# A change to a kernel

A Trainium2 kernel in raw Bass. Each change is traced through the code before it is run; then its result is given, and at the end why.

## The inputs

From the reference program:

~~~python
kernel_name = 'mk_flamingo_gated_d2_seqx_r8_4b876e'
~~~

The reference program's inputs, by name, type and shape:

~~~text
x: float32 [16, 128, 128]
ctx_1024: float32 [16, 77, 128]
g_xattn: float32 [2]
g_ffn: float32 [2]
L0_xattn_W: float32 [128, 128]
L0_xattn_b: float32 [128]
L0_ffn_input_ids: int32 [2, 64]
L0_ffn_gate_w: float32 [16, 128]
L0_ffn_gate_b: float32 [16]
L0_ffn_w13: float32 [16, 128, 128]
L0_ffn_w2: float32 [16, 128, 64]
L0_ffn_w13_s: float32 [128, 128]
L0_ffn_w2_s: float32 [128, 64]
L1_xattn_Wq: float32 [128, 128]
L1_xattn_bq: float32 [128]
L1_xattn_Wk: float32 [128, 128]
L1_xattn_bk: float32 [128]
L1_xattn_Wv: float32 [128, 128]
L1_xattn_bv: float32 [128]
L1_xattn_Wo: float32 [128, 128]
L1_xattn_bo: float32 [128]
L1_ffn_router_w: float32 [8, 128]
L1_ffn_up_proj: float32 [8, 128, 256]
L1_ffn_down_proj: float32 [8, 128, 128]
~~~

## The kernel

This version passes the check below. Parts that the changes do not touch are left out, as marked.

~~~python
from contextlib import ExitStack
import concourse.bass as bass
from concourse import mybir
F32 = mybir.dt.float32
F32R = mybir.dt.float32r
ALU = mybir.AluOpType
ACT = mybir.ActivationFunctionType
AX = mybir.AxisListType.X
P = 128
NB = 16
S = 77
GB = 4
NG = NB // GB
GT = GB * P
GS = GB * S
NH, HD = 16, 8
HG = 4
NHG = NH // HG
HK = NH * S
NU = 2
UH = NH // NU
UK = UH * S
HV = HD + 1
CU = -(-UK // P)
NC = NU * CU
EPS = 1e-5
START = 1
RING = 4
WARM = 12
LOW = -1e30
GONE = -3e30
QSCALE = float(HD) ** -0.5
def chunk_rows(c):
    return min(P, UK - c % CU * P)
def chunk_col(c):
    return c // CU * UK + c % CU * P
def chunk_head(c):
    return c % CU * P // S
def chunk_heads(c):
    return (c % CU * P + chunk_rows(c) - 1) // S + 1 - chunk_head(c)
def value_pieces():
    out = []
    for h in range(NH):
        k = 0
        while k < S:
            at = h % UH * S + k
            n = min(S - k, P - at % P)
            out.append((h, h // UH * CU + at // P, at % P, k, n))
            k += n
    return out
class Moe:
    def __init__(self, name, phase, experts, topk, units, shared, scale, x_base, lo_base, route_base):
        self.name, self.phase, self.E, self.K = name, phase, experts, topk
        self.units, self.shared, self.scale = units, shared, scale
        self.W = experts + 8 - topk
        self.x_base, self.lo_base, self.route_base = x_base, lo_base, route_base
def flamingo(nc, x, ctxT, ctx, w0, w4, gate_router, w13, w2, up, down, consts, out, comb_rows):
    with ExitStack() as stack:
        at = [16512]
        def sb(name, shape, dt=F32, offset=None):
            size = 4
            for n in shape[1:]:
                size *= n
            if offset is None:
                offset = at[0]
                at[0] += -(-size // 32) * 32
            place[name] = offset
            return nc.alloc_sbuf_tensor_at(name, shape, dt, offset=offset)
        place = {}
        def psum(name, shape=(P, 512)):
            return stack.enter_context(nc.psum_tensor(name, list(shape), F32))
        def sem(name):
            return stack.enter_context(nc.semaphore(name))
        X = sb("X", [P, NB * P])
# ... lines 75 to 77 left out
        KT = sb("KT", [P, 2, 2, HG * S], F32R)
        qq = sb("qq", [P, 2, 2, GT], F32R)
        VS = sb("VS", [P, NC, 3, NB, HV])
        VX = sb("VX", [P, 2, NC, P])
        WBH = sb("WBH", [P, 17 * P], F32R)
        WBL = sb("WBL", [P, 17 * P], F32R)
        UPH = sb("UPH", [P, 8 * 2 * P], F32R)
        UPL = sb("UPL", [P, 8 * 2 * P], F32R)
# ... lines 86 to 89 left out
        PX = sb("PX", [P, 2, HK], F32, place["sg"])
        CN = sb("CN", [P, NB, P])
        cT = sb("cT", [P, NB * S])
        downw = sb("downw", [P, 8, P])
        MT = sb("MT", [P, NB * S + 48])
# ... lines 95 to 97 left out
        CR = sb("CR", [P, RING, GT], F32, place["CN"])
        CB = sb("CB", [P, 4 * P + 28])
        I, B0 = CB[:, 0:P], CB[:, P:2 * P]
# ... lines 101 to 105 left out
        WX = W4[:, 1:4, :]
        WXo = sb("WXo", [P, P])
        WQH = sb("WQH", [P, P], F32R)
        WQL = sb("WQL", [P, P], F32R)
        W0 = sb("W0", [P, P])
        graw = sb("graw", [P, 24])
        GW = sb("GW", [P, 48], F32R)
        kk = sb("kk", [P, 2, NB * S], F32R)
        kh, kl = kk[:, 0, :], kk[:, 1, :]
        PA = sb("PA", [P, GS], F32, place["sg"] + 3 * 1280)
# ... lines 116 to 150 left out
        S4 = psum("S4", (P, 4 * 512))
        bank = [S4[:, i * 512:(i + 1) * 512] for i in range(4)] + [psum("bank4")]
        Ybank = psum("Ybank", (P, 2 * 512))
        Tb = psum("Tb")
        bO9 = [Ybank[:, GT + u * P:GT + (u + 1) * P] for u in range(NU)]
        bOT, bWo = Tb[:, 0:P], Tb[:, P:2 * P]
        bV = [bank[2], bank[3], bank[2], bank[3]]
        bK = [Ybank[:, 0:GT], Ybank[:, GT:2 * GT], bank[4], Ybank[:, GT:2 * GT]]
        Gb, Ub, Eb = bank[0:2], bank[2:4], bank[4]
        in_id, in_ctx, in_small, in_w, in_w0, in_gw = map(sem, (
            "in_id", "in_ctx", "in_small", "in_w", "in_w0", "in_gw"))
# ... lines 162 to 168 left out
        statsA, aggrA, varA, powA, rstdA_rdy = map(sem, ("statsA", "aggrA", "varA", "powA", "rstdA_rdy"))
        stats, aggr, var_rdy, rstd_rdy, xn_rdy, xnT, xh_rdy, xl_rdy, x_done = map(sem, (
            "stats", "aggr", "var_rdy", "rstd_rdy", "xn_rdy", "xnT", "xh_rdy", "xl_rdy", "x_done"))
        a_sc, a_max, a_exp, a_ptr, a_ptc, a_rec, a_r, a_pv = map(sem, (
            "a_sc", "a_max", "a_exp", "a_ptr", "a_ptc", "a_rec", "a_r", "a_pv"))
# ... lines 174 to 181 left out
        q_mm, q_h, q_l, bo_add = map(sem, ("q_mm", "q_h", "q_l", "bo_add"))
        c_sc, c_mx, c_sub, c_exp, c_tr, c_ev, c_pv, c_rs, c_norm, c_ot, c_otc, c_wo, c_fin = map(sem, (
            "c_sc", "c_mx", "c_sub", "c_exp", "c_tr", "c_ev", "c_pv", "c_rs", "c_norm", "c_ot", "c_otc", "c_wo",
            "c_fin"))
        vx_zero = sem("vx_zero")
# ... lines 187 to 209 left out
        def wait_apart(eng, semaphore, value):
            eng.wait_ge(semaphore, value)
            eng.sem_inc(passed[eng], 1)
        def slot(g):
            return (g % 2) * GT
        def used(g, k):
            return not (isinstance(g, int) and g == 0 and k < 2)
        pieces = value_pieces()
        block = stack.enter_context(nc.Block())
        @block.sync
        def _(sp):
            def load_x(g):
                sp.dma_start(X[:, g * GT:(g + 1) * GT], x[:, g * GT:(g + 1) * GT]).then_inc(in_x[g], 16)
            def load_cT(half):
                cols = slice(half * 2 * GS, (half + 1) * 2 * GS)
                sp.dma_start(cT[:, cols], ctxT[:, cols]).then_inc(in_ct[half], 16)
# ... lines 226 to 266 left out
            for g in range(NG):
                sp.wait_ge(x_done, START + mD.x_base + g + 1)
                sp.dma_start(out[:, g * GT:(g + 1) * GT], X[:, g * GT:(g + 1) * GT]).then_inc(stored, 16)
            sp.wait_ge(stored, 16 * NG)
        @block.gpsimd
        def _(pool):
# ... lines 273 to 280 left out
            def inv_std(n):
                pool.wait_ge(var_rdy, n)
                nc.gpsimd.tensor_tensor(rstd[:], ve[:], mhalf[:], ALU.pow).then_inc(rstd_rdy, 1)
            def inv_stdA(n):
                par = n % 2
                pool.wait_ge(varA, n)
                if n > 2:
                    pool.wait_ge(xn_rdy, n - 2)
                nc.gpsimd.tensor_tensor(rstdA[:, par], veA[:, par], mhalf[:], ALU.pow).then_inc(powA, 1)
                wait_apart(pool, powA, n)
                nc.gpsimd.tensor_tensor(shiftA[:, par], lessA[:, par], rstdA[:, par], ALU.mult).then_inc(rstdA_rdy, 1)
            def expand_keys(n, par, first=False):
                if not first:
                    pool.wait_ge(c_sc, n - 1)
                keys = kk[:, :, bass.ds(n * S, S)].bitcast(F32).unsqueeze(2).to_broadcast([P, 2, HG, S])
                heads = mask4.unsqueeze(1).unsqueeze(3).to_broadcast([P, 2, HG, S])
                nc.gpsimd.tensor_tensor(KT[:, par].rearrange("p a (h k) -> p a h k", h=HG), keys, heads,
                                        ALU.mult).then_inc(ks_done, 1)
            def split_w13(n):
                part = slice(n * GT, min(17 * P, (n + 1) * GT))
                nc.gpsimd.tensor_copy(WBH[:, part], w13raw[:, part]).then_inc(w_split, 1)
                wait_apart(pool, w_split, 2 * n + 1)
                nc.gpsimd.tensor_tensor(WBL[:, part], w13raw[:, part], WBH[:, part].bitcast(F32),
                                        ALU.subtract).then_inc(w_split, 1)
# ... lines 305 to 323 left out
            def split_up(n):
                part = bass.ds(n * 512, 512)
                nc.gpsimd.tensor_copy(UPH[:, part], upraw[:, part]).then_inc(up_split, 1)
                wait_apart(pool, up_split, 2 * n + 1)
                nc.gpsimd.tensor_tensor(UPL[:, part], upraw[:, part], UPH[:, part].bitcast(F32),
                                        ALU.subtract).then_inc(up_split, 1)
            def add_bo(g):
                wait_apart(pool, xn_rdy, 2 * NG + g + 1)
                xg = X[:, bass.ds(g * GT, GT)].rearrange("p (b d) -> p b d", b=GB)
                nc.gpsimd.tensor_tensor(xg, xg, tgbo.unsqueeze(1).to_broadcast([P, GB, P]),
                                        ALU.add).then_inc(bo_add, 1)
# ... lines 335 to 343 left out
            def place_values(n, par, first=False):
                if not first:
                    wait_apart(pool, c_pv, START + n - 1)
                src = VS[:, :, :, bass.ds(n, 1), :].rearrange("p (u j) i a d -> p u j i (a d)", u=NU)
# ... lines 348 to 352 left out
                i.then_inc(vx_rdy, 1)
            def c_body(g, last):
                for t in range(GB):
                    if not (last and t >= GB - 2):
                        expand_keys(GB * g + t + 2, t % 2)
                    if not (last and t == GB - 1):
                        place_values(GB * g + t + 1, (t + 1) % 2)
                    if t == 0:
                        add_bo(g)
                    if t == 2 and not last:
                        inv_std(2 * NG + 3 + g)
                        norm_apply(2 * NG + 3 + g, (g + 2) % NG)
# ... lines 365 to 384 left out
        def _(pe):
# ... lines 386 to 388 left out
            def setup_scores(g):
                pe.wait_ge(in_ct[g // 2], 16)
                mm(bank[g][:, 0:GS], W0[:], cT[:, g * GS:(g + 1) * GS], start=True, stop=True).then_inc(su_mm, 1)
            def setup_values(g):
                for t in range(GB):
                    b = g * GB + t
                    i = mm(bV[g][0:S, t * P:(t + 1) * P], cT[:, b * S:(b + 1) * S], W4[:, 2, :], start=True, stop=True)
                i.then_inc(v_mm, 1)
            def setup_keys(g):
                mm(bK[g][:, 0:GS], W4[:, 1, :], cT[:, g * GS:(g + 1) * GS], start=True, stop=True).then_inc(k_mm, 1)
            def norm_T(n):
                pe.wait_ge(xn_rdy, n)
                for t in range(GB):
                    i = tr(Tb[:, t * P:(t + 1) * P], xn[:, t * P:(t + 1) * P], I)
                i.then_inc(xnT, 1)
            bT, bO = bank[1], bank[4]
            def a_turn(n):
                if n > 1:
                    pe.wait_ge(xh_rdy, n - 1)
                norm_T(n)
            def a_scores(g):
                pe.wait_ge(su_a, g + 1)
                pe.wait_ge(xh_rdy, g + 1)
                if g >= 2:
                    pe.wait_ge(a_exp, g - 1)
                mm(Ybank[:, slot(g):slot(g) + GS], B0, cT[:, g * GS:(g + 1) * GS], start=True, stop=False,
                   skip_group_check=True)
                for t in range(GB):
                    i = mm(Ybank[:, slot(g) + t * S:slot(g) + (t + 1) * S], xf[:, g % 2, t * P:(t + 1) * P],
                           MT[:, g * GS + t * S:g * GS + (t + 1) * S], start=False, stop=t == GB - 1,
                           skip_group_check=True)
                i.then_inc(a_sc, 1)
            def a_probs_T(g):
                pe.wait_ge(a_exp, g + 1)
                pe.wait_ge(a_ptc, START + g)
                for t in range(GB):
                    i = tr(bT[0:S, t * P:(t + 1) * P], PA[:, t * S:(t + 1) * S], I)
                i.then_inc(a_ptr, 1)
            def a_mix(g):
                pe.wait_ge(a_ptc, START + g + 1)
                pe.wait_ge(x_done, START + g)
                for t in range(GB):
                    i = mm(bO[:, t * P:(t + 1) * P], ptA[:, t * P:(t + 1) * P], CN[0:S, g * GB + t, :],
                           start=True, stop=True)
                i.then_inc(a_pv, 1)
            pe.wait_ge(built, 1)
            for n in range(WARM):
                mm(bank[4][:], qq[:, 0, 0, 0:P], qq[:, 0, 1, :], start=True, stop=True)
            pe.wait_ge(in_w0, 16)
            setup_scores(0)
# ... lines 439 to 451 left out
            def split3(dst, w, col, xs, inc):
                for n, (wp, xp) in enumerate(((w[0], xh), (w[0], xl), (w[1], xh))):
                    i = mm(dst, wp[:, col:col + P], xp[:, bass.ds(xs, GT)], start=n == 0, stop=n == 2)
                i.then_inc(inc, 1)
            def m_gate(m, g, k):
                split3(Gb[k % 2][:], (m.wh, m.wl), m.gcol(k), slot(g), m.g_done)
            def m_linear(m, g, k):
                split3(Ub[k % 2][:], (m.wh, m.wl), m.ucol(k), slot(g), m.u_done)
            def m_up(m, g, k, ring=True):
                if ring:
                    pe.wait_ge(m.t2, m.units * g + k - 1)
                if k == 0:
                    pe.wait_ge(xl_rdy, m.lo_base + g + 1)
                m_gate(m, g, k)
                m_linear(m, g, k)
            def m_down(m, g, k):
                wait_apart(pe, m.h_done, START + m.units * g + k + 1)
                if k == 0:
                    pe.wait_ge(m.y_cp, START + g - 1)
                mm(Ybank[:, bass.ds(slot(g), GT)], m.wd[:, k, :], hb[:, k % 2, :], start=k == 0,
                   stop=k == m.units - 1, skip_group_check=True).then_inc(m.dn, 1)
            def shared_down(g):
                pe.wait_ge(w2s_lo, 1)
                wait_apart(pe, sh_lo, g + 1)
                for n in range(2):
                    mm(Ybank[:, bass.ds(slot(g), GT)], W2S[:, n, :], hst[:], start=False, stop=False,
                       skip_group_check=True)
            def m_turn(m, g, to):
                pe.wait_ge(m.y_cp, START + g + 1)
                pe.wait_ge(x_done, START + m.x_base + g)
                for t in range(GB):
                    i = tr(to[:, t * P:(t + 1) * P], ysb[:, t * P:(t + 1) * P], I)
                i.then_inc(m.y_tr, 1)
            def m_logits(m, g):
                pe.wait_ge(gw_hi, 2)
                pe.wait_ge(xl_rdy, m.lo_base + g + 1)
                for t in range(GB):
                    at, own = slot(g) + t * P, 2 * m.E * t
                    mm(Tb[:, own:own + 2 * m.E], xh[:, at:at + P], GW[:, m.gw:m.gw + 2 * m.E], start=True, stop=False)
                    i = mm(Tb[:, own:own + m.E], xl[:, at:at + P], GW[:, m.gw:m.gw + m.E], start=False, stop=True)
                i.then_inc(route["mm"], 1)
            def m_route_T(m, g):
                pe.wait_ge(route["comb"], m.route_base + g + 1)
                tr(Tb[0:GB * m.E, 0:P], m.comb[:].rearrange("p t e -> p (t e)"), I).then_inc(route["tr"], 1)
            def m_body(m, g, nxt, then=None, ahead=None):
                more = nxt is not None and nxt[1] is m
                route_next = nxt is not None and nxt[1] is not None
                for k in range(m.units):
                    if k + 2 < m.units:
                        m_up(m, g, k + 2)
                    elif more:
                        m_up(m, g + 1, k + 2 - m.units)
                    if k == 0 and m.shared:
                        pe.wait_ge(x_done, START + m.x_base + g - 1)
                        split3(Eb[:], (m.wh, m.wl), 2 * m.units * P, slot(g), sh_up)
                    if k == 0 and nxt is not None:
                        pe.wait_ge(route["rdy"], m.route_base + g + 1)
                        norm_T(nxt[0])
                    if k == 1 and route_next:
                        m_logits(nxt[1], nxt[2])
                    if k == 5 and route_next:
                        m_route_T(nxt[1], nxt[2])
                    if ahead:
                        ahead(k)
                    m_down(m, g, k)
                    if k == 3 and m.shared:
                        shared_down(g)
                    if k == 1 and m.shared:
                        pe.wait_ge(sh_hid, g + 1)
                    if k == 1 and used(g, 0):
                        m_turn(m, g - 1, Eb)
                    if then:
                        then(k)
            a_probs_T(0)
            a_turn(3)
            a_mix(0)
            setup_values(1)
            a_scores(2)
            a_probs_T(1)
            a_turn(4)
            a_mix(1)
            pe.wait_ge(v_done, 1)
            setup_values(2)
            a_scores(3)
            pe.wait_ge(wo_rdy, 1)
            mm(bank[0][:, 0:P], bvc, WXo[:], start=True, stop=True).then_inc(bv_mm, 1)
            a_probs_T(2)
            a_turn(5)
            a_mix(2)
            pe.wait_ge(v_done, 2)
            setup_values(3)
            m_logits(mB, 0)
            a_probs_T(3)
            setup_keys(0)
            a_mix(3)
            setup_keys(1)
            m_route_T(mB, 0)
            pe.wait_ge(w_split, 10)
            pe.wait_ge(bo_rdy, 1)
            pe.wait_ge(v_done, 3)
            m = mB
            m_up(m, 0, 0, ring=False)
            pe.wait_ge(x_done, START + NG)
            setup_keys(2)
            pe.wait_ge(v_done, NG)
            pe.wait_ge(a_ptc, START + NG)
            m_up(m, 0, 1, ring=False)
            pe.wait_ge(k_l, 2)
            setup_keys(3)
            pe.wait_ge(k_l, 3)
            m_body(m, 0, (NG + 2, m, 1))
            pe.wait_ge(k_l, NG)
            for g in range(1, NG - 1):
                m_body(m, g, (NG + g + 2, m, g + 1))
            bP = [bank[4], Ybank[:, 0:GT], bank[4]]
            def c_query(g):
                pe.wait_ge(wq_lo, 1)
                pe.wait_ge(xl_rdy, NG + g + 1)
                for n, (wp, xp) in enumerate(((WQH, xh), (WQH, xl), (WQL, xh))):
                    i = mm(Tb[:], wp[:], xp[:, bass.ds(slot(g), GT)], start=n == 0, stop=n == 2)
                i.then_inc(q_mm, 1)
            def c_scores(g, t):
                n = GB * g + t
                if t == 0:
                    pe.wait_ge(q_l, g + 1)
                pe.wait_ge(ks_done, n + 1)
                if n:
                    pe.wait_ge(c_sub, START + NU * n)
                for a, b in ((0, 0), (0, 1), (1, 0), (1, 1)):
                    for s in range(NHG):
                        rows = slice(32 * s, 32 * (s + 1))
                        i = mm(bank[s][:, 0:HG * S], qq[rows, g % 2, a, t * P:(t + 1) * P], KT[rows, t % 2, b, :],
                               start=a + b == 0, stop=a + b == 2)
                i.then_inc(c_sc, 1)
            def c_transpose(g, t, r):
                n = GB * g + t
                pe.wait_ge(c_exp, NU * n + (1 if r == 0 else 2))
                pe.wait_ge(c_ev, START + 3 * n + (1 if r == 2 else 0))
                for c in range(4 * r, min(NC, 4 * r + 4)):
                    w = chunk_rows(c)
                    i = tr(bP[r][0:w, c % 4 * P:c % 4 * P + P], PX[:, t % 2, chunk_col(c):chunk_col(c) + w], I)
                i.then_inc(c_tr, 1)
            def c_mix(g, t, first, u):
                n = GB * g + t
                if u == 0:
                    pe.wait_ge(c_norm, START + n)
                    if first:
                        pe.wait_ge(mB.y_cp, START + NG)
                    pe.wait_ge(vx_rdy, n + 1)
                    pe.wait_ge(c_ev, START + 3 * n + 3)
                for c in range(u * CU, (u + 1) * CU):
                    w = chunk_rows(c)
                    i = mm(bO9[u], pt[0:w, t % 2, c * P:(c + 1) * P], VX[0:w, t % 2, c, :],
                           start=c % CU == 0, stop=c % CU == CU - 1)
                if u == NU - 1:
                    i.then_inc(c_pv, 1)
            def c_turn(g, t):
                n = GB * g + t
                pe.wait_ge(c_norm, START + n + 1)
                pe.wait_ge(c_fin, START + n)
                tr(bOT, On[:].rearrange("p h d -> p (h d)"), I).then_inc(c_ot, 1)
            def c_project(g, t):
                n = GB * g + t
                pe.wait_ge(c_otc, START + n + 1)
                mm(bWo, OTs[:], WXo[:], start=True, stop=True).then_inc(c_wo, 1)
            def c_body(g, last):
                for t in range(GB):
                    n = GB * g + t
                    if n + 1 < NB:
                        c_scores(*divmod(n + 1, GB))
                    c_transpose(g, t, 0)
                    if t == 1:
                        pe.wait_ge(xl_rdy, NG + g + 2)
                    if t == 2 and not last:
                        pe.wait_ge(q_l, g + 2)
                    if t == 2 and last:
                        pe.wait_ge(route["vals"], mD.route_base + 1)
                    if n >= 2:
                        c_turn(*divmod(n - 2, GB))
                    c_transpose(g, t, 1)
                    c_transpose(g, t, 2)
                    if n >= 2:
                        c_project(*divmod(n - 2, GB))
                    if n:
                        c_mix(*divmod(n - 1, GB), n == 1, 0)
                    if n >= 2 and (t < 2 or last and t == GB - 1):
                        pe.wait_ge(c_fin, START + n - 1)
                    if t == 0:
                        pe.wait_ge(x_done, START + 2 * NG)
                        norm_T(2 * NG + 2 + g)
                    if t == 1 and last:
                        m_logits(mD, 0)
                    if t == 1 and not last:
                        c_query(g + 1)
                    if t == GB - 1 and last:
                        m_route_T(mD, 0)
                    if n:
                        c_mix(*divmod(n - 1, GB), n == 1, 1)
            def c_ahead(k):
                if k == 3:
                    c_query(0)
            def c_begin(k):
                if k == mB.units - 1:
                    pe.wait_ge(mB.t2, NG * mB.units)
                    c_scores(0, 0)
            m_body(mB, NG - 1, (2 * NG + 1, None, 0), c_ahead, c_begin)
            m_turn(mB, NG - 1, Tb)
            pe.wait_ge(wo_rdy, 1)
            for g in range(NG - 1):
                c_body(g, False)
            c_body(NG - 1, True)
            pe.wait_ge(up_split, 8)
            pe.wait_ge(in_up, 96)
            pe.wait_ge(c_sub, START + NU * NB)
            m_gate(mD, 0, 0)
            m_linear(mD, 0, 0)
            pe.wait_ge(route["rdy"], mD.route_base + 1)
            c_turn(NG - 1, GB - 2)
            for u in range(NU):
                c_mix(NG - 1, GB - 1, False, u)
            c_project(NG - 1, GB - 2)
            m_gate(mD, 0, 1)
            m_linear(mD, 0, 1)
            c_turn(NG - 1, GB - 1)
            c_project(NG - 1, GB - 1)
            m = mD
            m_body(m, 0, (3 * NG + 2, m, 1))
            for g in range(1, NG - 1):
                m_body(m, g, (3 * NG + g + 2, m, g + 1))
            m_body(m, NG - 1, None)
            m_turn(m, NG - 1, Eb)
        @block.scalar
        def _(act):
            A = nc.scalar.activation
            for s in (a_ptc, c_ev, c_otc, mB.y_cp, mD.y_cp):
                act.sem_inc(s, START)
            act.dma_start(CB[:, 0:2 * P], consts[:, 0:2 * P]).then_inc(in_id, 16)
            act.dma_start(W0[:], w0).then_inc(in_w0, 16)
            act.dma_start(CB[:, 2 * P:], consts[:, 2 * P:]).then_inc(in_small, 16)
            act.dma_start(graw[:], gate_router).then_inc(in_gw, 16)
            def score_weights(g):
                act.wait_ge(su_mm, g + 1)
                A(MT[:, g * GS:(g + 1) * GS], bank[g][:, 0:GS], ACT.Copy).then_inc(su_a, 1)
            act.wait_ge(in_small, 16)
            A(tg, tg, ACT.Tanh).then_inc(tg_rdy, 1)
            A(cols[:, 1:2], cols[:, 1:2], ACT.Copy, scale=QSCALE).then_inc(tg_rdy, 1)
            score_weights(0)
            score_weights(1)
            def norm_hi(n, dst):
                act.wait_ge(xnT, n)
                A(dst, Tb[:], ACT.Copy).then_inc(xh_rdy, 1)
            def norm_apply(n, g):
                par = n % 2
                act.wait_ge(rstdA_rdy, n)
                act.wait_ge(xnT, n - 1)
                for t in range(GB):
                    i = A(xn[:, t * P:(t + 1) * P], X[:, g * GT + t * P:g * GT + (t + 1) * P], ACT.Identity,
                          bias=shiftA[:, par, t:t + 1], scale=rstdA[:, par, t:t + 1])
                i.then_inc(xn_rdy, 1)
            def a_exps(g):
                act.wait_ge(a_max, g + 1)
                act.wait_ge(a_ptr, START + g)
                for t in range(GB):
                    i = A(PA[:, t * S:(t + 1) * S], Ybank[:, slot(g) + t * S:slot(g) + (t + 1) * S], ACT.Exp,
                          bias=amax[:, t:t + 1], accum_out=asum[:, g % 2, 0, t:t + 1])
                i.then_inc(a_exp, 1)
            def a_probs(g):
                act.wait_ge(a_ptr, START + g + 1)
                act.wait_ge(a_pv, START + g)
                A(ptA[:], bank[1][0:S, :], ACT.Copy).then_inc(a_ptc, 1)
            def keys_hi(g):
                act.wait_ge(k_mm, g + 1)
                A(kh[:, g * GS:(g + 1) * GS], bK[g][:, 0:GS], ACT.Identity, bias=cols[:, 2:3]).then_inc(k_h, 1)
            def m_silu(m, g, k):
                act.wait_ge(m.g_done, m.units * g + k + 1)
                if used(g, k):
                    act.wait_ge(m.h_done, START + m.units * g + k - 1)
                A(sg[:, k % 2, :], Gb[k % 2][:], ACT.Silu).then_inc(m.s_done, 1)
            def m_route_act(m, g):
                if m is mB:
                    act.wait_ge(route["add"], g + 1)
                    A(score[:], lgt[:], ACT.Tanh, scale=0.5).then_inc(route["act"], 1)
            def m_route_tanh(m, g):
                if m is mD:
                    act.wait_ge(route["z"], g + 1)
                    A(score[:, :, 0:8], lgt[:, :, 0:8], ACT.Tanh, scale=0.5).then_inc(route["tanh"], 1)
            def m_route_copy(m, g, first=False):
                act.wait_ge(route["tr"], m.route_base + g + 1)
                if not first:
                    act.wait_ge(rows_out, 16 * (m.route_base + g))
                A(ct[0:GB * m.E, :], Tb[0:GB * m.E, 0:P], ACT.Copy).then_inc(route["rdy"], 1)
            def m_y_copy(m, g):
                act.wait_ge(m.dn, START + m.units * (g + 1))
                act.wait_ge(m.y_tr, START + g)
                A(ysb[:], Ybank[:, bass.ds(slot(g), GT)], ACT.Identity, scale=tg[:, m.tg:m.tg + 1]).then_inc(m.y_cp, 1)
            def m_body(m, g, nxt, then=None, begun=0):
                for k in range(m.units):
                    if k >= begun:
                        m_silu(m, g, k)
                    if then:
                        then(k)
                    if k == 1 and used(g, 0):
                        m_y_copy(m, g - 1)
                    if k == 2 and m.shared:
                        act.wait_ge(sh_up, g + 1)
                        if used(g, 0):
                            act.wait_ge(sh_lo, g)
                        A(hs[:], Eb[64:P, :], ACT.Silu).then_inc(sh_silu, 1)
                    if k == 3 and m.shared:
                        act.wait_ge(sh_hid, g + 1)
                        if used(g, 0):
                            act.wait_ge(m.dn, START + m.units * (g - 1) + 5)
                        A(hst[0:64, :], hs[:], ACT.Copy).then_inc(sh_hi, 1)
                    if nxt is not None and k == 2:
                        norm_hi(nxt[0], xh[:, bass.ds(slot(nxt[2]), GT)])
                    if nxt is not None and nxt[1] is not None and k == 3:
                        m_route_act(nxt[1], nxt[2])
                    if nxt is not None and nxt[1] is not None and k == m.units - 3:
                        m_route_tanh(nxt[1], nxt[2])
                    if nxt is not None and nxt[1] is not None and k == m.units - 2:
                        m_route_copy(nxt[1], nxt[2])
            norm_hi(1, xf[:, 0])
            score_weights(2)
            score_weights(3)
            act.wait_ge(in_w, 16)
            A(WQH[:], W4[:, 0, :], ACT.Copy, scale=QSCALE).then_inc(su_a, 1)
            norm_hi(2, xf[:, 1])
            a_exps(0)
            norm_apply(3, 2)
            a_probs(0)
            norm_hi(3, xf[:, 0])
            a_exps(1)
            norm_apply(4, 3)
            a_probs(1)
            norm_hi(4, xf[:, 1])
            a_exps(2)
            norm_apply(5, 0)
            a_probs(2)
            norm_hi(5, xh[:, 0:GT])
            a_exps(3)
            m_route_act(mB, 0)
            a_probs(3)
            keys_hi(0)
            keys_hi(1)
            m_route_copy(mB, 0, first=True)
            m = mB
            m_silu(m, 0, 0)
            keys_hi(2)
            m_silu(m, 0, 1)
            keys_hi(3)
            def place_values(g, k):
                n = m.units * g + k - 4
                if n == 0:
                    act.wait_ge(v_done, NG)
                    act.wait_ge(vs_zero, 1)
                if 0 <= n < len(pieces):
                    h, c, row, key, rows = pieces[n]
                    act.dma_start(VS[row:row + rows, c, h % UH - chunk_head(c)], Vn[key:key + rows, h]).then_inc(in_vs, 16)
            m_body(m, 0, (NG + 2, m, 1), lambda k: place_values(0, k), begun=2)
            for g in range(1, NG - 1):
                m_body(m, g, (NG + g + 2, m, g + 1), lambda k: place_values(g, k))
            def c_query(g):
                act.wait_ge(q_mm, g + 1)
                A(qq[:, g % 2, 0, :], Tb[:], ACT.Identity, bias=cols[:, 1:2]).then_inc(q_h, 1)
            def c_exps(g, t, u):
                n = GB * g + t
                act.wait_ge(c_sub, START + NU * n + u + 1)
                p = PX[:, t % 2, u * UK:(u + 1) * UK]
                A(p, p, ACT.Exp).then_inc(c_exp, 1)
            bPa = [bank[4], Ybank[:, 0:GT], bank[4]]
            def c_copy(g, t, r, first=False):
                n = GB * g + t
                act.wait_ge(c_tr, START + 3 * n + r + 1)
                if not (first and t == 0):
                    act.wait_ge(c_pv, START + n - 1)
                w = min(NC, 4 * r + 4) * P - 4 * r * P
                A(pt[:, t % 2, 4 * r * P:4 * r * P + w], bPa[r][:, 0:w], ACT.Copy).then_inc(c_ev, 1)
            def c_turned(g, t):
                n = GB * g + t
                act.wait_ge(c_ot, START + n + 1)
                act.wait_ge(c_wo, START + n)
                A(OTs[:], bOT, ACT.Copy).then_inc(c_otc, 1)
            def c_body(g, last):
                for t in range(GB):
                    n = GB * g + t
                    c_copy(g, t, 0, n == 0)
                    if n >= 2:
                        c_turned(*divmod(n - 2, GB))
                    if t == GB - 1 and last:
                        m_route_tanh(mD, 0)
                    c_copy(g, t, 1, n == 0)
                    c_copy(g, t, 2, n == 0)
                    if n + 1 < NB:
                        c_exps(*divmod(n + 1, GB), 0)
                    if t == 0:
                        norm_hi(2 * NG + 2 + g, xh[:, slot(g + 1):slot(g + 1) + GT])
                    if t == 1 and not last:
                        c_query(g + 1)
                    if t == GB - 1 and last:
                        m_route_copy(mD, 0)
                    if n + 1 < NB:
                        c_exps(*divmod(n + 1, GB), 1)
            def c_ahead(k):
                place_values(NG - 1, k)
                if k == 4:
                    c_query(0)
            m_body(m, NG - 1, (2 * NG + 1, None, 0), c_ahead)
            m_y_copy(m, NG - 1)
            for u in range(NU):
                c_exps(0, 0, u)
            for g in range(NG - 1):
                c_body(g, False)
            c_body(NG - 1, True)
            m_silu(mD, 0, 0)
            c_turned(NG - 1, GB - 2)
            m_silu(mD, 0, 1)
            c_turned(NG - 1, GB - 1)
            m = mD
            m_body(m, 0, (3 * NG + 2, m, 1), begun=2)
            with act.Fori(1, NG - 1) as g:
                m_body(m, g, (3 * NG + g + 2, m, g + 1))
            m_body(m, NG - 1, None)
            m_y_copy(m, NG - 1)
        @block.vector
        def _(dve):
            V = nc.vector
            for s in (stats, aggr, var_rdy):
                dve.sem_inc(s, NG + 1)
            dve.wait_ge(built, 1)
            for s in (x_done, mB.h_done, mD.h_done, c_sub, c_norm, c_fin):
                dve.sem_inc(s, START)
            def xt(g, t):
                return X[:, bass.ds(g * GT + t * P, P)]
            def norm_stats(n, g):
                for t in range(GB):
                    i = V.bn_stats(st[:, t, :], xt(g, t))
                i.then_inc(stats, 1)
                wait_apart(dve, stats, n)
                for t in range(GB):
                    i = V.bn_aggr(mv[:, t, :], st[:, t, :])
                i.then_inc(aggr, 1)
                dve.wait_ge(aggr, n)
                V.tensor_scalar(ve[:], mv[:, :, 1], EPS, None, ALU.add).then_inc(var_rdy, 1)
            def norm_apply(n, g, first=False):
                dve.wait_ge(rstd_rdy, n)
                if not first:
                    dve.wait_ge(xnT, n - 1)
                for t in range(GB):
                    i = V.tensor_scalar(xn[:, t * P:(t + 1) * P], xt(g, t), mv[:, t, 0:1], rstd[:, t:t + 1],
                                        ALU.subtract, ALU.mult)
                i.then_inc(xn_rdy, 1)
            def norm_lo(n, g):
                dve.wait_ge(xh_rdy, n)
                V.tensor_tensor(xl[:, bass.ds(slot(g), GT)], Tb[:], xh[:, bass.ds(slot(g), GT)].bitcast(F32),
                                ALU.subtract).then_inc(xl_rdy, 1)
            def norm_statsA(n, g):
                par = n % 2
                if n > 2:
                    dve.wait_ge(xn_rdy, n - 2)
                for t in range(GB):
                    i = V.bn_stats(st[:, t, :], xt(g, t))
                i.then_inc(statsA, 1)
                wait_apart(dve, statsA, n)
                for t in range(GB):
                    i = V.bn_aggr(mvA[:, par, t, :], st[:, t, :])
# ... lines 917 to 931 left out
            def a_maxima(g):
                dve.wait_ge(a_sc, g + 1)
                sc = Ybank[:, slot(g):slot(g) + GS].rearrange("p (t k) -> p t k", t=GB)
                V.tensor_reduce(amax[:], sc, AX, ALU.max, negate=True).then_inc(a_max, 1)
            def a_share(g):
                own = asum[:, g % 2]
                dve.wait_ge(a_exp, g + 1)
                V.reciprocal(own[:, 1, :], own[:, 0, :]).then_inc(a_rec, 1)
                wait_apart(dve, a_rec, g + 1)
                V.tensor_scalar(own[:, 2, :], own[:, 1, :], tg[:, 0:1], None, ALU.mult).then_inc(a_r, 1)
            def a_update(g):
                dve.wait_ge(a_r, g + 1)
                dve.wait_ge(a_pv, START + g + 1)
                for t in range(GB):
                    i = V.scalar_tensor_tensor(out=xt(g, t), in0=bank[4][:, t * P:(t + 1) * P],
                                               scalar=asum[:, g % 2, 2, t:t + 1], in1=xt(g, t), op0=ALU.mult,
                                               op1=ALU.add)
                i.then_inc(x_done, 1)
            def values(g):
                dve.wait_ge(v_mm, g + 1)
                V.tensor_copy(Vn[0:S, :, g * GB:(g + 1) * GB, 0:HD].rearrange("p h b d -> p b h d"),
                              bV[g][0:S, :].rearrange("p (b h d) -> p b h d", b=GB, h=NH)).then_inc(v_done, 1)
            def keys_lo(g):
                own = slice(g * GS, (g + 1) * GS)
                dve.wait_ge(k_h, g + 1)
                V.scalar_tensor_tensor(out=kl[:, own], in0=bK[g][:, 0:GS], scalar=cols[:, 2:3], in1=kh[:, own].bitcast(F32),
                                       op0=ALU.add, op1=ALU.subtract).then_inc(k_l, 1)
            def route_add(m, g):
                n = m.route_base + g + 1
                dve.wait_ge(route["mm"], n)
                lg = Tb[:, 0:GB * 2 * m.E].rearrange("p (t u e) -> p t e u", t=GB, u=2)
                if m is mB:
                    V.tensor_reduce(lgt[:], lg, AX, ALU.add).then_inc(route["add"], 1)
                else:
                    V.tensor_reduce(m.vals[:, :, 0:m.E], lg, AX, ALU.add).then_inc(route["vals"], 1)
            def route_vals(m, g):
                if m is mB:
                    dve.wait_ge(route["act"], g + 1)
                    V.tensor_scalar(score[:], score[:], 0.5, 0.5, ALU.mult, ALU.add).then_inc(route["score"], 1)
                    dve.wait_ge(route["score"], g + 1)
                    V.tensor_tensor(m.vals[:, :, 0:m.E], score[:], gbr.unsqueeze(1).to_broadcast([P, GB, 16]),
                                    ALU.add).then_inc(route["vals"], 1)
            def route_top(m, g):
                n = m.route_base + g + 1
                wait_apart(dve, route["vals"], n)
                for t in range(GB):
                    i = V.max(top[:, t, :], m.vals[:, t, :])
                i.then_inc(route["top"], 1)
            def route_pick(m, g):
                n = m.route_base + g + 1
                dve.wait_ge(route["top"], n)
                if m is mD:
                    V.reduce_sum(rsm[:, 0, :], top[:, :, 0:2], AX).then_inc(route["pair"], 1)
                V.tensor_copy(m.keep[:, :, 0:m.K], top[:, :, 0:m.K]).then_inc(route["keep"], 1)
                if m is mD:
                    dve.wait_ge(route["pair"], g + 1)
                    V.scalar_tensor_tensor(out=lgt[:, :, 0:8], in0=m.vals[:, :, 0:8], scalar=2.0,
                                           in1=rsm[:, 0, :].unsqueeze(2).to_broadcast([P, GB, 8]),
                                           op0=ALU.mult, op1=ALU.subtract).then_inc(route["z"], 1)
                wait_apart(dve, route["keep"], n)
                for t in range(GB):
                    i = V.match_replace(m.rep[:, t, :], m.keep[:, t, :], m.vals[:, t, :], GONE)
                i.then_inc(route["rep"], 1)
            def route_weights(m, g):
                n = m.route_base + g + 1
                E = m.E
                dve.wait_ge(route["rep"], n)
                V.tensor_tensor(m.comb[:], m.rep[:, :, 0:E], m.vals[:, :, 0:E], ALU.is_lt).then_inc(route["msk"], 1)
                if m is mD:
                    dve.wait_ge(route["tanh"], g + 1)
                    V.tensor_scalar(score[:, :, 0:E], score[:, :, 0:E], 0.5, 0.5, ALU.mult,
                                    ALU.add).then_inc(route["score"], 1)
                    dve.wait_ge(route["msk"], n)
                    dve.wait_ge(route["score"], n)
                    V.tensor_tensor(m.comb[:], m.comb[:], score[:, :, 0:E], ALU.mult).then_inc(route["comb"], 1)
                    return
                dve.wait_ge(route["msk"], n)
                V.tensor_tensor(m.comb[:], m.comb[:], score[:, :, 0:E], ALU.mult).then_inc(route["w"], 1)
                dve.wait_ge(route["w"], n)
                V.reduce_sum(rsm[:, 0, :], m.comb[:], AX).then_inc(route["sum"], 1)
                dve.wait_ge(route["sum"], n)
                V.reciprocal(rsm[:, 1, :], rsm[:, 0, :]).then_inc(route["rec"], 1)
                dve.wait_ge(route["rec"], n)
                V.scalar_tensor_tensor(out=m.comb[:], in0=m.comb[:], scalar=m.scale,
                                       in1=rsm[:, 1, :].unsqueeze(2).to_broadcast([P, GB, E]),
                                       op0=ALU.mult, op1=ALU.mult).then_inc(route["comb"], 1)
            def m_gated(m, g, k):
                dve.wait_ge(m.s_done, m.units * g + k + 1)
                dve.wait_ge(m.u_done, m.units * g + k + 1)
                V.tensor_tensor(sg[:, k % 2, :], sg[:, k % 2, :], Ub[k % 2][:], ALU.mult).then_inc(m.t2, 1)
            def m_weighted(m, g, k):
                dve.wait_ge(m.t2, m.units * g + k + 1)
                dve.wait_ge(ring_in[k % RING], 16 * m.per * (2 * g + k // RING) + m.ring_in0 + 16 * m.per)
                if used(g, k):
                    dve.wait_ge(m.dn, START + m.units * g + k - 1)
                V.tensor_tensor(hb[:, k % 2, :], sg[:, k % 2, :], CR[:, k % RING, :], ALU.mult).then_inc(m.h_done, 1)
            def m_update(m, g, src):
                dve.wait_ge(m.y_tr, START + g + 1)
                xg = X[:, bass.ds(g * GT, GT)]
                V.tensor_tensor(xg, src[:], xg, ALU.add).then_inc(x_done, 1)
            def m_body(m, g, nxt, then=None, stats_of=None, apply_next=True, begun=0, weighted=0):
                for k in range(m.units):
                    if k >= begun:
                        m_gated(m, g, k)
                    if k >= weighted:
                        m_weighted(m, g, k)
                    if then:
                        then(k)
                    if k == 1 and m.shared:
                        dve.wait_ge(sh_silu, g + 1)
                        V.tensor_tensor(hs[:], hs[:], Eb[0:64, :], ALU.mult).then_inc(sh_hid, 1)
                    if k == 2 and m.shared:
                        dve.wait_ge(sh_hi, g + 1)
                        V.tensor_tensor(hst[64:P, :], hs[:], hst[0:64, :].bitcast(F32), ALU.subtract).then_inc(sh_lo, 1)
                    if k == 2 and used(g, 0):
                        m_update(m, g - 1, Eb)
                    if nxt is None:
                        continue
                    n, nm, ng = nxt
                    if k == 1:
                        norm_lo(n, ng)
                    if nm is not None and k == 2:
                        route_add(nm, ng)
                    if nm is not None and k == 3:
                        route_vals(nm, ng)
                        route_top(nm, ng)
                    if nm is not None and k == 4:
                        route_pick(nm, ng)
                    if nm is not None and k == 5:
                        route_weights(nm, ng)
                    if stats_of is not None and k == (m.units - 2 if nm is not None else m.units - 5):
                        norm_stats(n + 1, stats_of)
                    if stats_of is not None and apply_next and k == m.units - 1:
                        norm_apply(n + 1, stats_of)
                if then:
                    then(m.units)
# ... lines 1068 to 1094 left out
            a_update(0)
            dve.wait_ge(x_done, START + 1)
            norm_statsA(5, 0)
            values(1)
# ... lines 1099 to 1104 left out
            dve.wait_ge(bv_mm, 1)
            V.scalar_tensor_tensor(out=tgbo, in0=tgbo, scalar=tg[:, 1:2], in1=bank[0][:, 0:P], op0=ALU.mult,
                                   op1=ALU.add).then_inc(bo_rdy, 1)
            norm_lo(NG + 1, 0)
# ... lines 1109 to 1116 left out
            a_update(3)
            norm_stats(NG + 2, 1)
            keys_lo(0)
            keys_lo(1)
            m = mB
            m_gated(m, 0, 0)
            keys_lo(2)
            norm_apply(NG + 2, 1)
            m_gated(m, 0, 1)
            def b_first(k):
                if k == 1:
                    keys_lo(3)
                if k == 5:
                    dve.wait_ge(su_a, NG + 1)
                    V.scalar_tensor_tensor(out=WQL[:], in0=W4[:, 0, :], scalar=QSCALE, in1=WQH[:].bitcast(F32),
                                           op0=ALU.mult, op1=ALU.subtract).then_inc(wq_lo, 1)
            m_body(m, 0, (NG + 2, m, 1), b_first, stats_of=2, begun=2)
            with dve.Fori(1, NG - 1) as g:
                m_body(m, g, (NG + g + 2, m, g + 1), stats_of=(g + 2) % NG)
            def c_query_low(g):
                dve.wait_ge(q_h, g + 1)
                V.scalar_tensor_tensor(out=qq[:, g % 2, 1, :], in0=Tb[:], scalar=cols[:, 1:2],
                                       in1=qq[:, g % 2, 0, :].bitcast(F32), op0=ALU.add, op1=ALU.subtract).then_inc(q_l, 1)
            def pair(u):
                return S4[:, 2 * u * 512:2 * (u + 1) * 512].rearrange("p (s c) -> p s c", s=2)[:, :, 0:HG * S].rearrange(
                    "p s (h k) -> p s h k", h=HG)
            def c_max(g, t, u):
                n = GB * g + t
                dve.wait_ge(c_sc, n + 1)
                V.tensor_reduce(cmx[:, 2 * u:2 * u + 2, :], pair(u), AX, ALU.max, negate=True).then_inc(c_mx, 1)
            def c_center(g, t, u, first=False):
                n = GB * g + t
                dve.wait_ge(c_mx, NU * n + u + 1)
                if not first:
                    dve.wait_ge(c_tr, START + 3 * n - 3)
                V.tensor_tensor(PX[:, t % 2, u * UK:(u + 1) * UK].rearrange("p (s h k) -> p s h k", s=2, h=HG), pair(u),
                                cmx[:, 2 * u:2 * u + 2, :].unsqueeze(3).to_broadcast([P, 2, HG, S]),
                                ALU.add).then_inc(c_sub, 1)
            def c_normalize(g, t):
                n = GB * g + t
                mixed = Ybank[:, GT:GT + NU * P].rearrange("p (u c) -> p u c", u=NU)[:, :, 0:UH * HV].rearrange(
                    "p u (h d) -> p u h d", h=UH)
                share = rec[:].rearrange("p (u h) -> p u h", u=NU)
                dve.wait_ge(c_pv, START + n + 1)
                V.reciprocal(share, mixed[:, :, :, HD]).then_inc(c_rs, 1)
                dve.wait_ge(c_rs, n + 1)
                dve.wait_ge(c_ot, START + n)
                V.tensor_tensor(On[:].rearrange("p (u h) d -> p u h d", u=NU), mixed[:, :, :, 0:HD],
                                share.unsqueeze(3).to_broadcast([P, NU, UH, HD]), ALU.mult).then_inc(c_norm, 1)
            def c_final(g, t):
                n = GB * g + t
                if t == 0:
                    dve.wait_ge(bo_add, g + 1)
                dve.wait_ge(c_wo, START + n + 1)
                V.tensor_tensor(xt(g, t), bWo, xt(g, t), ALU.add).then_inc(c_fin, 1)
            def c_body(g, last):
                for t in range(GB):
                    n = GB * g + t
                    ahead = n + 1 < NB
                    if n >= 2:
                        c_normalize(*divmod(n - 2, GB))
                    if n == 0:
                        m_update(mB, NG - 1, Tb)
                    if ahead:
                        c_max(*divmod(n + 1, GB), 0)
                        c_center(*divmod(n + 1, GB), 0)
                    else:
                        route_top(mD, 0)
                        route_pick(mD, 0)
                        route_weights(mD, 0)
                    if n >= 2:
                        c_final(*divmod(n - 2, GB))
                    if ahead:
                        c_max(*divmod(n + 1, GB), 1)
                        c_center(*divmod(n + 1, GB), 1)
                    if t == 0:
                        norm_lo(2 * NG + 2 + g, g + 1)
                    if t == 1 and not last:
                        c_query_low(g + 1)
                    if t == 1 and last:
                        route_add(mD, 0)
                    if t == 2 and not last:
                        norm_stats(2 * NG + 3 + g, (g + 2) % NG)
            def c_ahead(k):
                if k == 4:
                    c_query_low(0)
                if k == mB.units:
                    for u in range(NU):
                        c_max(0, 0, u)
                        c_center(0, 0, u, first=True)
            m_body(m, NG - 1, (2 * NG + 1, None, 0), c_ahead, stats_of=1, apply_next=False)
            for g in range(NG - 1):
                c_body(g, False)
            c_body(NG - 1, True)
            c_normalize(NG - 1, GB - 2)
            norm_stats(3 * NG + 2, 1)
            m = mD
            m_gated(m, 0, 0)
            c_final(NG - 1, GB - 2)
            c_normalize(NG - 1, GB - 1)
            m_weighted(m, 0, 0)
            m_gated(m, 0, 1)
            c_final(NG - 1, GB - 1)
            norm_apply(3 * NG + 2, 1)
            for g in range(NG - 1):
                m_body(m, g, (3 * NG + g + 2, m, g + 1), stats_of=g + 2 if g + 2 < NG else None,
                       begun=0 if g else 2, weighted=0 if g else 1)
            m_body(m, NG - 1, None)
            m_update(m, NG - 1, Eb)
_INS = ['x', 'ctxT', 'ctx', 'W0', 'w4', 'gate_router', 'w13', 'w2', 'up', 'down', 'consts']
def laid_out(a):
    import numpy as _np
    f = {k: _np.asarray(v) for k, v in a.items()}
    spread = lambda v: _np.broadcast_to(v.reshape(1, -1), (P, v.size))
    across = lambda v: _np.broadcast_to(v.reshape(-1, 1), (P, P))
    heads = _np.zeros((P, HG), _np.float32)
    for r in range(P):
        heads[r, r % 32 // HD] = 1.0
    w13 = f['L0_ffn_w13'].reshape(8, 2, 2, 64, P).transpose(4, 2, 0, 1, 3).reshape(P, 16 * P)
    w13_s = _np.concatenate([f['L0_ffn_w13_s'][64:P], f['L0_ffn_w13_s'][0:64]], 0).T
    w2 = f['L0_ffn_w2'].reshape(8, 2, P, 64).transpose(1, 3, 0, 2).reshape(P, 8, P)
    w2_s = _np.concatenate([f['L0_ffn_w2_s'].T, f['L0_ffn_w2_s'].T], 0).reshape(P, 1, P)
    return {
        'x': f['x'].transpose(1, 0, 2).reshape(P, NB * P),
        'ctxT': f['ctx_1024'].transpose(2, 0, 1).reshape(P, NB * S),
        'ctx': f['ctx_1024'].transpose(1, 0, 2),
        'W0': f['L0_xattn_W'],
        'w4': _np.stack([f['L1_xattn_W' + n].T for n in 'qkvo'], 1),
        'gate_router': _np.concatenate([f['L0_ffn_gate_w'], f['L1_ffn_router_w']], 0).T,
        'w13': _np.concatenate([w13, w13_s], 1),
        'w2': _np.concatenate([w2, w2_s], 1),
        'up': f['L1_ffn_up_proj'].transpose(1, 0, 2).reshape(P, 16 * P),
        'down': f['L1_ffn_down_proj'].transpose(1, 0, 2),
        'consts': _np.concatenate([
            _np.eye(P, dtype=_np.float32), across(f['L0_xattn_b']), across(f['L1_xattn_bv']),
            spread(f['L1_xattn_bo']), spread(f['L0_ffn_gate_b']), f['L0_xattn_b'].reshape(P, 1),
            f['L1_xattn_bq'].reshape(P, 1), f['L1_xattn_bk'].reshape(P, 1), _np.zeros((P, 1), _np.float32),
            spread(f['g_xattn']), spread(f['g_ffn']), heads], 1)}
def kernel(**inputs):
    import numpy as _np
    import concourse.bacc as _bacc
    from concourse import mybir as _mybir
    from concourse.bass_utils import run_bass_kernel_spmd as _run
    laid = laid_out(inputs)
    nc = _bacc.Bacc("TRN2", target_bir_lowering=False, num_devices=1)
    arrays, args = {}, []
    for name in _INS:
        a = _np.ascontiguousarray(laid[name])
        arrays[f"in_{name}"] = a
        args.append(nc.dram_tensor(f"in_{name}", a.shape, _mybir.dt.from_np(a.dtype), kind="ExternalInput").ap())
    args.append(nc.dram_tensor("out_x", (P, NB * P), _mybir.dt.float32, kind="ExternalOutput").ap())
    args.append(nc.dram_tensor("comb_rows", (2 * NG, 16, GT), _mybir.dt.float32, kind="Internal").ap())
# ... lines 1269 to 1272 left out
~~~

## The check

Each version is built for the chip and then run in the instruction-level simulator with its race detector on. The run must end, and the outputs must be finite and agree with the reference within bounds. A version can fail by a data race, a semaphore race, a deadlock, NaN or inf, wrong values, a read of memory that it has not written, or a refusal by the build. The simulator fills memory that was never written with NaN and refuses most reads of bytes that still belong to an earlier tile.

## Change 1, to the kernel above

~~~diff
--- before.py
+++ after.py
@@ -629,11 +629,11 @@
                     if n >= 2:
                         c_turn(*divmod(n - 2, GB))
                     c_transpose(g, t, 1)
-                    c_transpose(g, t, 2)
+                    if n:
+                        c_mix(*divmod(n - 1, GB), n == 1, 0)
                     if n >= 2:
                         c_project(*divmod(n - 2, GB))
-                    if n:
-                        c_mix(*divmod(n - 1, GB), n == 1, 0)
+                    c_transpose(g, t, 2)
                     if n >= 2 and (t < 2 or last and t == GB - 1):
                         pe.wait_ge(c_fin, START + n - 1)
                     if t == 0:
@@ -840,9 +840,9 @@
                     if t == GB - 1 and last:
                         m_route_tanh(mD, 0)
                     c_copy(g, t, 1, n == 0)
-                    c_copy(g, t, 2, n == 0)
                     if n + 1 < NB:
                         c_exps(*divmod(n + 1, GB), 0)
+                    c_copy(g, t, 2, n == 0)
                     if t == 0:
                         norm_hi(2 * NG + 2 + g, xh[:, slot(g + 1):slot(g + 1) + GT])
                     if t == 1 and not last:
@@ -1184,10 +1184,11 @@
                         route_top(mD, 0)
                         route_pick(mD, 0)
                         route_weights(mD, 0)
+                    if ahead:
+                        c_max(*divmod(n + 1, GB), 1)
                     if n >= 2:
                         c_final(*divmod(n - 2, GB))
                     if ahead:
-                        c_max(*divmod(n + 1, GB), 1)
                         c_center(*divmod(n + 1, GB), 1)
                     if t == 0:
                         norm_lo(2 * NG + 2 + g, g + 1)
~~~

### Trace

1. Hunks, in order.
   - PE `c_body`: `c_mix(n-1, u=0)` moves up to follow `c_transpose(g, t, 1)`. `c_project(n-2)` stays, and `c_transpose(g, t, 2)` drops to after both. Touches bO9 (second Ybank bank), bP[2] = bank4, bWo in Tb, pt, VX, c_tr, c_ev, c_wo.
   - ACT `c_body`: `c_exps(n+1, 0)` moves before `c_copy(g, t, 2)`. Touches PX, pt, bank4, c_exp, c_ev.
   - DVE `c_body`: `c_max(n+1, 1)` moves before `c_final(n-2)`. Touches cmx[:, 2:4], banks 2 and 3, c_mx, c_fin.

2. Do the counts still mean the same event? c_tr is raised in the order r=0,1,2 by PE. c_ev is raised by copies 0,1,2 on ACT. c_exp goes u=0 then u=1, and c_mx goes u=0 then u=1. No pair on one semaphore swaps, and each keeps its one engine here, so every threshold names the same instruction.

3. Can the earlier mix read pt or VX too soon? At n=1, `c_mix(0, u=0)` needs c_norm START+0, `mB.y_cp` START+NG, vx_rdy 1 and c_ev START+3, which is all three copies of n=0. At n=8 it needs c_ev START+24, the third copy of n=7. It reads pt parity 1 while copies of n=8 write parity 0. Those copies wait for `c_pv, START + n - 1`, the end of mix 6, the last user of parity 0. VX of parity 1 is held until `place_values(9)` passes c_pv START+8. All explicit.

4. Does mix u=0 collide in PSUM? bO9[0] is columns 512 to 639 of Ybank, in its second 2 KiB bank. bP[1], which ACT may be reading in `c_copy(..., 1)`, is the first bank. The reader of the second bank is `c_normalize(n-2)`, and `pe.wait_ge(c_norm, START + n)` with the mix's own index n-1 requires that normalize. Group u=0 ends with stop before u=1 starts; the transposes between go to bank4, so no `first_mm` clears an open sum (the Trainium skill's PSUM page limits the clear to one bank and the written quadrants).

5. Can the delayed third transpose overwrite bank4? It waits `c_ev, START + 3 * n + 1`, copy 0 of the same n. The next `c_transpose(n+1, 0)` waits START+3n+3, which includes copy 2. That closes the ring although exps now sit between the copies.

6. Does anything lean on c_wo implying transpose 2? Formerly project followed it. `c_final` after c_wo touches Tb and X only. The following `c_center(n+1, 1)` waits c_tr START+3n, the third transpose of n-1, before rewriting that PX parity. Tb itself: `c_turn` waits c_fin, `c_project` waits c_otc, and the c_fin wait before norm_T, c_query, m_logits and m_route_T still follows project.

7. Is there a cycle with ACT holding copy 2 behind exps?
   - `c_exps(n+1, 0)` needs `c_center(n+1, 0)`. That needs `c_scores(n+1)`, first on PE in iteration n, and transpose 2 of n-1, from the previous iteration.
   - DVE work before it is `c_normalize(n-2)`, needing c_pv START+n-1 from iteration n-1, or m_update at n=0. None needs copy 2 of n.

8. Is there a cycle with PE blocked in the mix before project? For n at least 2, `c_turn(n-2)` already waits c_norm START+n-1, the same value. c_ev START+3n needs copy 2 of n-1, behind exps(n, 0), whose center depends on scores(n), issued at the start of PE iteration n-1. vx_rdy n is place_values(n-1), in pool iteration n-2, gated by c_pv of mix n-3. In pool iteration t=2, inv_std waits on DVE stats, but the value needed for that PE iteration was placed at t=0. No loop.

9. Hoisted max: c_sc n+2 comes from scores(n+1), ahead of PE's later waits. cmx[:, 2:4] was last read by `c_center(n, 1)`; normalize, max and center for u=0 lie between on DVE. `c_center(n+1, 0)` reads the disjoint cmx[:, 0:2]. Banks 2 and 3 are not rewritten until scores(n+2) sees all centers through c_sub START+2(n+2).

10. Last trip, n=15: no scores, exps or max (`ahead` false). PE: transpose 0, turn 13, transpose 1, mix 14 u=0 (c_ev START+45), project 13, transpose 2 (START+46), c_fin START+14. DVE reaches `c_final(13)` after route_weights; its tanh comes from ACT after copy 0 and c_turned(13), both already possible. The tail `c_mix(15)` waits c_ev START+48. sg over PX is written only after mD.g_done, which follows the transposes on PE, where the Trainium skill says matmuls complete in program order.

11. Part of pool place_values is left out; its c_pv wait is printed. No fault was found. The riskiest access is the early bO9[0] write, closed by the c_norm wait inside `c_mix`; the c_ev waits close bank4. The forecast is a pass.

Verdict before the run: it passes the check (chance of passing: 94 in 100).

### Result

The version passed the check. It also gave the right result on a Trainium2 chip.

## Why change 1 passed

A near version failed with a data race:

~~~text
PsumBankConflict: PSUM bank conflict (core 0): Activation READ(Tb) and the earlier PE WRITE(Tb) both use PSUM bank 7, partitions 0-31, and nothing orders them: the earlier instruction is PE instruction #536 and engine Activation is only synchronized with PE instructions through #530.
Prior Instruction I-1506 :  PE Matmult out=[dt.float32@Tb_set+384:[[512, 104], [1, 128]]] in=[dt.float32@CB_74_set:[[540, 128], [1, 128]], dt.float32@PX_65_set+1128:[[2464, 128], [1, 104]]] start_tensor_calc=True stop_tensor_calc=True is_transpose=True tile_size=(128, 128) tile_position=(0, 0)  update:S[c_tr]++1
[cut]
~~~

From that version to this one (the hunks that bear on the fault; 2 others are left out):

~~~diff
--- before.py
+++ after.py
@@ -564,5 +564,5 @@
             for g in range(1, NG - 1):
                 m_body(m, g, (NG + g + 2, m, g + 1))
-            bP = [bank[4], Ybank[:, 0:GT], Tb[:, 2 * P:4 * P]]
+            bP = [bank[4], Ybank[:, 0:GT], bank[4]]
             def c_query(g):
                 pe.wait_ge(wq_lo, 1)
@@ -587,5 +587,5 @@
                 n = GB * g + t
                 pe.wait_ge(c_exp, NU * n + (1 if r == 0 else 2))
-                pe.wait_ge(c_ev, START + 3 * n)
+                pe.wait_ge(c_ev, START + 3 * n + (1 if r == 2 else 0))
                 for c in range(4 * r, min(NC, 4 * r + 4)):
                     w = chunk_rows(c)
@@ -630,16 +630,13 @@
                         c_turn(*divmod(n - 2, GB))
                     c_transpose(g, t, 1)
-                    if n == 0:
-                        pe.wait_ge(x_done, START + 2 * NG)
-                    c_transpose(g, t, 2)
+                    if n:
+                        c_mix(*divmod(n - 1, GB), n == 1, 0)
                     if n >= 2:
                         c_project(*divmod(n - 2, GB))
-                    if n:
-                        c_mix(*divmod(n - 1, GB), n == 1, 0)
+                    c_transpose(g, t, 2)
                     if n >= 2 and (t < 2 or last and t == GB - 1):
                         pe.wait_ge(c_fin, START + n - 1)
-                    if t == 0 or t == 1 and not last:
-                        pe.wait_ge(c_ev, START + 3 * n + 3)
                     if t == 0:
+                        pe.wait_ge(x_done, START + 2 * NG)
                         norm_T(2 * NG + 2 + g)
                     if t == 1 and last:
@@ -822,5 +819,5 @@
                 p = PX[:, t % 2, u * UK:(u + 1) * UK]
                 A(p, p, ACT.Exp).then_inc(c_exp, 1)
-            bPa = [bank[4], Ybank[:, 0:GT], Tb[:, 2 * P:4 * P]]
+            bPa = [bank[4], Ybank[:, 0:GT], bank[4]]
             def c_copy(g, t, r, first=False):
                 n = GB * g + t
~~~

The easiest place to break is the third transpose group. Its target bank is read by ACT, and ACT's `c_copy(g, t, 2, n == 0)` now comes after `c_exps(*divmod(n + 1, GB), 0)`. `bP` sends it to `bank[4]`, which group 0 also uses. `c_ev, START + 3 * n + (1 if r == 2 else 0)` holds it until copy 0 has read that bank. The next group 0 waits START+3(n+1), which is copy 2.

In the near version `bP[2]` was `Tb[:, 2 * P:4 * P]`. The message's write at `Tb_set+384` with 104 rows is chunk 9: 616-512 = 104, and PX column 616+512 = 1128. The ACT read is likely `c_turned` reading `bOT`, which the message does not name. Its newest wait on PE is `c_turn`'s c_ot (its c_wo wait here asks only for START, which PE adds at its start), and `c_turn` plus four and two transposes fits #530 to #536. The columns differ, but the bank does not. The rule is in the message and in the Trainium skill's PSUM page: order engines by bank and quadrant, not by address.

Here group 2 leaves Tb alone. The next Tb write after `c_turn` is `c_project`, which waits `c_otc`, ACT's finished read.

The trace in hindsight. Steps 5 and 6 decided it: START+3n+1 closes bank4, and "`c_project` waits c_otc" closes the Tb read that the near version lost. Step 9 is false in "normalize, max and center for u=0 lie between on DVE": `c_normalize` runs only for n of 2 or more, so at n=0 and n=1 only the max and center remain from that list, with `m_update` at n=0. The disjoint slices and c_sc still hold. Step 4's "the transposes between go to bank4" is true of group 2 only: at t=0 `norm_T`, and at n=15 `m_route_T`, also transpose between the two mix halves, into Tb. Neither touches the second Ybank bank, so the step's conclusion stands. The other thresholds recount correctly: 24, 45, 46 and 48. The pass settles steps 7, 8 and 10 on deadlock for this build. Step 11 flagged the left-out part of pool `place_values`. Step 10's overlay of sg on PX leans partly on a left-out line.

To carry over. When PE writes are reordered or moved to another PSUM tile, list every ACT and DVE read or write of the whole bank, not only of the columns, and find the wait that orders each one against the new position.
